# A change to a kernel

A Trainium2 kernel in raw Bass. Each change is traced through the code before it is run; then its result is given, and at the end why.

## The inputs

From the reference program:

~~~python
kernel_name = 'mk_gnn_preln_d2_gnn_r8_076e07'
~~~

The reference program's inputs, by name, type and shape:

~~~text
x: float32 [6250, 256]
src: int32 [100000]
dst: int32 [100000]
edge_type_6: int32 [100000]
node_type_3: int32 [6250]
L0_gnn_Wk: float32 [3, 256, 256]
L0_gnn_bk: float32 [3, 256]
L0_gnn_Wq: float32 [3, 256, 256]
L0_gnn_bq: float32 [3, 256]
L0_gnn_Wv: float32 [3, 256, 256]
L0_gnn_bv: float32 [3, 256]
L0_gnn_Wa: float32 [3, 256, 256]
L0_gnn_ba: float32 [3, 256]
L0_gnn_rel_pri: float32 [6, 4]
L0_gnn_rel_att: float32 [6, 4, 64, 64]
L0_gnn_rel_msg: float32 [6, 4, 64, 64]
L0_gnn_skip: float32 [3]
L0_gnn_ln_g: float32 [3, 256]
L0_gnn_ln_b: float32 [3, 256]
L1_gnn_W: float32 [256, 256]
L1_gnn_att_src: float32 [4, 64]
L1_gnn_att_dst: float32 [4, 64]
L1_gnn_bias: float32 [256]
L1_gnn_gamma: float32 [256]
L1_gnn_beta: float32 [256]
~~~

## The kernel

This version passes the check below. Parts that the changes do not touch are left out, as marked.

~~~python
from contextlib import ExitStack
import concourse.bass as bass
from concourse import mybir
from concourse.alu_op_type import AluOpType as ALU
P = 128
N, D, H, DK, R, T = 6250, 256, 4, 64, 6, 3
E = 100000
NB = -(-N // P)
NP = NB * P
NLAST = N - (NB - 1) * P
SUP = 2 * P
NS = 392
# ... lines 13 to 15 left out
VT = 4
NT = NV // VT
NC = 2 * NV
# ... lines 19 to 24 left out
MSG = D + 2 * H
# ... lines 26 to 38 left out
ds, ts = bass.ds, bass.ts
# ... lines 40 to 42 left out
        self.engine, self.sem, self.n = engine, sem, 0
# ... lines 44 to 51 left out
    def sem(self, name):
        self.sems.append(self.nc.alloc_semaphore(name))
        return self.sems[-1]
# ... lines 55 to 62 left out
        return nc.dram_tensor(name, shape, dt, kind="Internal").ap()
# ... lines 64 to 75 left out
def consts(nc, ctx, ntype, xs):
    def sb(name, shape, dt=F32):
        return ctx.enter_context(nc.sbuf_tensor(name, shape, dt))
# ... lines 79 to 83 left out
    sem = nc.alloc_semaphore("const_done")
# ... lines 85 to 114 left out
def order_nodes(nc, ctx):
    def sb(name, shape, dt=F32):
        return ctx.enter_context(nc.sbuf_tensor(name, shape, dt))
    return dict(tm=sb("tm", [NB, T, P]), posi=sb("tposi", [P, NB], I32), padi=sb("tpadi", [P, PADS], I32), styp=sb("styp", [1, SB], I32))
def order_edges(nc, c, dr, src, dst, etype, o, x, xs):
# ... lines 120 to 123 left out
    with Stage(nc) as tmp:
        def sb(name, shape, dt=F32):
            return tmp.enter_context(nc.sbuf_tensor(name, shape, dt))
        cur = sb("o_cur", [EQ, 3, EC], I32)
        flag = sb("o_flag", [1, 1], I32)
        with Stage(nc) as chk:
# ... lines 130 to 135 left out
            def small(name, shape):
                return chk.enter_context(nc.sbuf_tensor(name, shape, F32))
# ... lines 138 to 154 left out
            with nc.Block() as block:
# ... lines 156 to 180 left out
                def _(dve):
                    step = Chain(dve, s_st)
                    tt, tsc, stt, copy = (nc.vector.tensor_tensor, nc.vector.tensor_scalar, nc.vector.scalar_tensor_tensor, nc.vector.tensor_copy)
# ... lines 184 to 238 left out
def rank_edges(nc, dr, dst, fields, cur, EQ, EC, PC, G, tmp):
    def sb(name, shape, dt=F32):
        return tmp.enter_context(nc.sbuf_tensor(name, shape, dt))
# ... lines 242 to 251 left out
    before = sb("o_before", [EQ, PC])
# ... lines 253 to 318 left out
def edge_tables(nc, ctx, o):
    def keep(name, shape, dt=F32):
        return ctx.enter_context(nc.sbuf_tensor(name, shape, dt))
    return dict(dr=keep("dr", [P, NC]), kvi=keep("kvi", [P, NC], I32), srci=keep("srci", [P, NC], I32),
             same=keep("same", [P, NV]), blk=keep("blk", [1, NV], I32), drrow=keep("drrow", [P, VT, SUP], BF16),
             types=keep("types", [P, NB, T]), firstc=keep("firstc", [P, NC]),
             last=keep("lastvisit", [P, NB], I32), styp=o["styp"])
def prepare_edges(nc, v, c, dr, src, dst, etype, o, xs, mv, scale, shift, weights, given):
# ... lines 327 to 330 left out
    with Stage(nc) as tmp:
        def sb(name, shape, dt=F32):
            return tmp.enter_context(nc.sbuf_tensor(name, shape, dt))
        def sem(name):
            return tmp.sem(name)
# ... lines 336 to 373 left out
        with nc.Block() as block:
# ... lines 375 to 493 left out
                step(nc.vector.tensor_copy(v["blk"][:], bfull[0:1, :]))
# ... lines 495 to 535 left out
                step(nc.vector.tensor_copy(v["types"][:].rearrange("p b t -> p t b"),
                                           psum[:, 0, 0:T * NB].rearrange("p (t b) -> p t b", t=T)))
# ... lines 538 to 556 left out
            def _(pe):
                mm = nc.tensor.matmul
# ... lines 559 to 603 left out
def project(nc, c, dr, v, qs, q_back, weights, a):
    K3 = 65
    W = 2 * D
    with Stage(nc) as tmp:
        def sb(name, shape, dt=F32):
            return tmp.enter_context(nc.sbuf_tensor(name, shape, dt))
        def sem(name):
            return tmp.sem(name)
# ... lines 612 to 616 left out
        hT = sb("hT", [P, 2, 2 * P])
# ... lines 618 to 624 left out
        psT = tmp.enter_context(nc.psum_tensor("psT", [P, 512], F32))
        psKV = tmp.enter_context(nc.psum_tensor("psKV", [P, 512], F32))
        psQ = tmp.enter_context(nc.psum_tensor("psQ", [P, 512], F32))
        psU = tmp.enter_context(nc.psum_tensor("psU", [P, 512], F32))
        psR = tmp.enter_context(nc.psum_tensor("psR", [P, 4, 512], F32))
        w_in = weights["w_in"]
        zero, ready, tr, hT_done, m_done, q_out, kv_out, tr2, kvT_done, id_done = map(sem, (
# ... lines 632 to 637 left out
        LO, HI = 3, 47
        def blk(b):
            return 0 <= b < SB if isinstance(b, int) else True
        def later(b, n=1):
            return b >= n if isinstance(b, int) else True
        def sweep(engine, step):
            def place(n):
                return n, n % 4, n // 4
            for n in range(-1, LO):
                step(lambda d: place(n + d))
            with engine.Fori(0, (HI - LO) // 4) as t:
                for k in range(4):
                    step(lambda d: (t * 4 + (LO + k + d), (LO + k + d) % 4, t + (LO + k + d) // 4))
            for n in range(HI, SB + 1):
                step(lambda d: place(n + d))
        with nc.Block() as block:
# ... lines 654 to 680 left out
                def step(at):
                    if blk(at(3)[0]):
                        rows_in(*at(3))
# ... lines 684 to 711 left out
                def step(at):
                    if blk(at(1)[0]):
                        hidden(*at(1))
                    if blk(at(0)[0]):
                        rows(*at(0))
                    if blk(at(-1)[0]):
                        relations(*at(-1))
                sweep(act, step)
            @block.vector
            def _(dve):
                begin = Chain(dve, sem("pj_begin"))
# ... lines 723 to 747 left out
                def turned(b, m, q):
# ... lines 749 to 761 left out
                def step(at):
                    if blk(at(0)[0]):
                        queries(*at(0))
                    if blk(at(-1)[0]):
                        relations(*at(-1))
                    if blk(at(0)[0]):
                        turned(*at(0))
                    if blk(at(2)[0]):
                        places(*at(2))
# ... lines 771 to 773 left out
            def _(pe):
                mm = nc.tensor.matmul
# ... lines 776 to 783 left out
                def product(b, m, q):
                    if isinstance(b, int):
                        kind = pe.value_load(v["styp"][0:1, b:b + 1], min_val=0, max_val=T - 1)
                    else:
                        if m == LO % 4:
                            pe.load(regs, v["styp"][0:1, ds(b, 4)])
                        kind = pe.snap(regs[(m - LO) % 4], min_val=0, max_val=T - 1)
# ... lines 791 to 808 left out
                def relations(b, m, q):
                    pe.wait_ge(kvT_done, b + 1)
                    for n in range(2):
                        for g in range(2):
# ... lines 813 to 818 left out
                            for u in range(2):
                                k = 4 * n + 2 * g + u
                                half = slice(u * DK, (u + 1) * DK)
                                mm(psR[:, k % 4, 0:R * DK], kvT[half, m % 2, 2 * n + g], rel[half, n, g].rearrange("p r e -> p (r e)"),
                                   start=True, stop=True).then_inc(rel_done[k], 1)
                def step(at):
                    if blk(at(1)[0]):
                        turn(*at(1))
                    if blk(at(0)[0]):
                        product(*at(0))
                    if blk(at(-1)[0]):
                        relations(*at(-1))
                    if blk(at(0)[0]):
                        turn_rows(*at(0))
# ... lines 833 to 836 left out
SLOTS = 4 * GS
NI = NC // SLOTS
def edge_scores(nc, c, dr, v, layer, table, index, node, width, node_in, early):
    L = layer
    vcol = D if L == 0 else 0
    cols = D if L == 0 else 2 * H
    with Stage(nc) as tmp:
        def sb(name, shape, dt=F32):
            return tmp.enter_context(nc.sbuf_tensor(f"{name}{L}", shape, dt))
        def sem(name):
            return tmp.sem(f"{name}{L}")
# ... lines 848 to 855 left out
        psB = tmp.enter_context(nc.psum_tensor(f"psB{L}", [P, 2, 512], F32))
# ... lines 857 to 860 left out
        used, bc_done, off_done, hot_done, dst_done, prod_done, sc_done, sc_kept = map(sem, (
            "used", "bc_done", "off_done", "hot_done", "dst_done", "prod_done", "sc_done", "sc_kept"))
        tr_done, tr_out = map(sem, ("atr_done", "atr_out"))
        wr = [sem("awr0_"), sem("awr1_")]
        NX = CT * (1 + (L == 1))
        with nc.Block() as block:
# ... lines 867 to 895 left out
            def _(pe):
# ... lines 897 to 899 left out
                with pe.Fori(0, NI) as i:
# ... lines 901 to 903 left out
                    def spread_places(t):
                        pe.wait_ge(off_done, i * (SLOTS // 2) + t + 1)
                        row = c["identb"][0:NT, ds(i * (SLOTS // 2 // VT) + t // VT, 1)].to_broadcast([NT, P])
                        nc.tensor.matmul(psB[:, t % 2, 0:SUP], row, v["drrow"][0:NT, t % VT], start=True, stop=True).then_inc(bc_done, 1)
                    spread_places(0)
                    for t in range(SLOTS // 2):
# ... lines 910 to 912 left out
                        for j in range(2):
                            k = 2 * t + j
                            pe.wait_ge(prod_done, i * SLOTS + k + 1)
                            nc.tensor.matmul(psD[:, k % 4, 0:cols], hot[:, t % 2, j * P:(j + 1) * P],
                                             node[:, ds(blk[t], 1)].rearrange("p o d -> p (o d)"), start=True, stop=True).then_inc(dst_done, 1)
# ... lines 918 to 927 left out
            def _(act):
                act.sem_inc(off_done, 2)
                with act.Fori(0, NI) as i:
                    for t in range(SLOTS // 2):
                        V = i * (SLOTS // 2) + t
                        act.wait_ge(bc_done, V + 1)
                        nc.scalar.activation(off[:, t % 2], psB[:, t % 2, 0:SUP], ACT.Abs, bias=c["npiota"][:, 0:1]).then_inc(off_done, 1)
                        act.wait_ge(off_done, V + 3)
                        act.wait_ge(dst_done, 2 * V)
                        nc.scalar.activation(hot[:, t % 2], off[:, t % 2], ACT.Relu, bias=1.0, scale=-1.0).then_inc(hot_done, 1)
            @block.vector
            def _(dve):
# ... lines 940 to 942 left out
                with dve.Fori(0, NI) as i:
# ... lines 944 to 947 left out
                    for k in range(SLOTS):
# ... lines 949 to 956 left out
                        else:
                            nc.vector.tensor_tensor(sc[:, k], rows[:, k, D:D + H], psD[:, k % 4, 0:H], ALU.add).then_inc(sc_done, 1)
                            nc.vector.tensor_copy(own[:, :, ds(K + k, 1)].rearrange("p h o -> p (h o)"), psD[:, k % 4, H:2 * H]).then_inc(prod_done, 1)
# ... lines 960 to 982 left out
def softmax_by_relation(nc, c, dr):
    with Stage(nc) as tmp:
        def sb(name, shape, dt=F32):
            return tmp.enter_context(nc.sbuf_tensor(name, shape, dt))
        def sem(name):
            return tmp.sem(name)
# ... lines 989 to 993 left out
        row = sb("s_row", [1, 2, 2, P])
# ... lines 995 to 998 left out
        psB = tmp.enter_context(nc.psum_tensor("s_psB", [P, 2, 512], F32))
        psF = tmp.enter_context(nc.psum_tensor("s_psF", [P, 512], F32))
        f_in, a_in, s_below, s_ex, s_w, s_out, s_set = map(sem, ("sm_f", "sm_a", "sm_below", "sm_ex", "sm_w", "sm_out", "sm_set"))
        far, mask, same, placed, used, fw_done, bw_done, ended, turned, ran_done, returned, topped = map(sem, (
# ... lines 1003 to 1005 left out
        with nc.Block() as block:
# ... lines 1007 to 1016 left out
            def _(act):
                act.wait_ge(f_in, 16 * (H + 1))
                def masks(n):
                    r = n % R
                    if n:
                        act.wait_ge(placed, min(n, R))
                        act.wait_ge(same, n)
                    nc.scalar.activation(mk[:], rel[:], ACT.Abs, scale=-1.0, bias=c["iota"][:, r:r + 1]).then_inc(far, 1)
                    act.wait_ge(far, n + 1)
                    if n >= 2:
                        act.wait_ge(used, n - 1)
                    nc.scalar.activation(eq[n % 2][:], mk[:], ACT.Relu, bias=1.0, scale=-1.0).then_inc(same, 1)
                    if n < R:
                        nc.scalar.activation(mk[:], mk[:], ACT.Copy, scale=-BIG).then_inc(mask, 1)
# ... lines 1031 to 1034 left out
                nc.scalar.activation(sel[:], rel[:], ACT.Relu, bias=1.0, scale=0.0).then_inc(s_set, 1)
# ... lines 1036 to 1041 left out
            def _(pe):
# ... lines 1043 to 1045 left out
                def ends(n):
# ... lines 1047 to 1051 left out
                    ins.then_inc(turned, 1)
# ... lines 1053 to 1065 left out
            def _(dve):
                step = Chain(dve, sem("sm_steps"))
                tt, tsc, stt, scan = (nc.vector.tensor_tensor, nc.vector.tensor_scalar, nc.vector.scalar_tensor_tensor,
# ... lines 1069 to 1078 left out
                def forward(n):
                    b = n % 2
                    op0, op1, low = (ALU.add, ALU.max, -BIG) if n < R else (ALU.mult, ALU.add, 0.0)
                    if n < R:
                        dve.wait_ge(mask, n + 1)
                        tt(x[b][:], att[:], mk[:], ALU.add).then_inc(placed, 1)
                    else:
                        stt(out=x[b][:], in0=rel[:], scalar=float(n - R), in1=att[:], op0=ALU.is_equal, op1=ALU.mult).then_inc(placed, 1)
# ... lines 1087 to 1089 left out
                def backward(n):
                    b = n % 2
                    op0, low = (ALU.add, -BIG) if n < R else (ALU.mult, 0.0)
                    if n >= 2:
                        dve.wait_ge(turned, n - 1)
# ... lines 1095 to 1099 left out
                def rows(n):
                    b = n % 2
                    op0, op1, low = (ALU.add, ALU.max, -BIG) if n < R else (ALU.mult, ALU.add, 0.0)
                    dve.wait_ge(turned, n + 1)
                    nc.vector.tensor_copy(row[:, b].rearrange("o k p -> o (k p)"), psE[0:1, b, 0:2 * P]).then_inc(taken, 1)
# ... lines 1105 to 1107 left out
                    scan(ran[0:1, b, 0, 1:P + 1], flag[0:1, 0], row[0:1, b, 0], low, op0, op1).then_inc(ran_done, 1)
                    scan(ran[0:1, b, 1, 0:P][:, ::-1], flag[0:1, 1][:, ::-1], row[0:1, b, 1][:, ::-1], low, op0, op1).then_inc(ran_done, 1)
                def total(n, ahead=None):
# ... lines 1111 to 1113 left out
                    nc.vector.tensor_copy(back[:, b], psB[:, b, 0:2]).then_inc(topped, 1)
                    dve.wait_ge(topped, 3 * n + 1)
                    stt(out=x[b][:], in0=pf[:], scalar=back[:, b, 0:1], in1=x[b][:], op0=op0, op1=op1).then_inc(topped, 1)
                    dve.wait_ge(topped, 3 * n + 2)
                    stt(out=x[b][:], in0=sf[:], scalar=back[:, b, 1:2], in1=x[b][:], op0=op0, op1=op1).then_inc(topped, 1)
# ... lines 1119 to 1145 left out
                step(nc.vector.reciprocal(sel[:], sel[:]))
                tt(att[:], att[:], sel[:], ALU.mult).then_inc(s_w, 1)
def sum_messages(nc, c, dr, v, layer, weights, nh, acc):
    L = layer
    width = D + nh
    V8 = SLOTS // 2
    with Stage(nc) as tmp:
        def sb(name, shape, dt=F32):
            return tmp.enter_context(nc.sbuf_tensor(f"{name}{L}", shape, dt))
        def sem(name):
            return tmp.sem(f"{name}{L}")
# ... lines 1157 to 1168 left out
        w_tr, w_out, ww_done, hot_done, far_done, last_hot, m_done, run_done, kept = map(sem, (
            "w_tr", "w_out", "ww_done", "vhot_done", "vfar_done", "vhot_last", "m_done", "run_done", "sum_kept"))
        NG = SLOTS // GS
        def weigh(engine, ops, i, g):
            engine.wait_ge(loaded[g], 16 * (i + 1))
            engine.wait_ge(m_done, i * V8 + 2 * g + 2)
            ops.tensor_tensor(
                wv[:, g * GS:(g + 1) * GS, 0:D].rearrange("p k (h d) -> p k h d", h=H),
                rows[:, g * GS:(g + 1) * GS].rearrange("p k (h d) -> p k h d", h=H),
                w[:, ts(i * NG + g, GS), 0:H].unsqueeze(3).to_broadcast([P, GS, H, DK]), ALU.mult).then_inc(wv_done[g % 2], 1)
        with nc.Block() as block:
            @block.sync
            def _(sp):
# ... lines 1182 to 1185 left out
                with sp.Fori(0, NI) as i:
                    for g in range(NG):
                        sp.wait_ge(wv_done[g % 2], i * (NG // 2) + g // 2 + 1)
                        o = dr["val"].rearrange("(i k p) d -> i p k d", k=GS, p=P)[ds(i * NG + g, 1)]
                        sp.dma_start(rows[:, g * GS:(g + 1) * GS], o.rearrange("o p k d -> (o p) k d")).then_inc(loaded[g], 16)
            @block.scalar
            def _(act):
                act.sem_inc(kept, V8)
                act.wait_ge(w_out, CT)
                def beside(i, g):
                    act.wait_ge(m_done, i * V8 + 2 * g + 2)
                    nc.scalar.copy(wv[:, g * GS:(g + 1) * GS, D:width], w[:, ts(i * NG + g, GS)]).then_inc(ww_done, 1)
                regs = [act.alloc_register(f"sblk{t}") for t in range(4)]
                def keep(i, visits):
                    if visits[0] % 4 == 0:
                        act.load(regs, v["blk"][0:1, ds(i * V8 + visits[0], 4)])
                    for t in visits:
# ... lines 1203 to 1206 left out
                        nc.scalar.copy(acc[:, ds(blk, 1)].rearrange("p o d -> p (o d)"), run[:, t]).then_inc(kept, 1)
                def places(i):
                    g = NG - 1
                    for k in range(GS):
                        ins = nc.scalar.activation(far[:, k], c["iota"][:], ACT.Abs, scale=-1.0, bias=v["dr"][:, ds(i * SLOTS + (g * GS + k), 1)])
# ... lines 1212 to 1214 left out
                    nc.scalar.activation(hot[:, g * GS:(g + 1) * GS], far[:], ACT.Relu, bias=1.0, scale=-1.0).then_inc(last_hot, 1)
# ... lines 1216 to 1225 left out
                with act.Fori(1, NI) as i:
# ... lines 1227 to 1229 left out
            def _(pool):
                pool.sem_inc(wv_done[1], NG // 2)
                pool.wait_ge(w_out, CT)
                with pool.Fori(0, NI) as i:
# ... lines 1234 to 1237 left out
            def _(pe):
# ... lines 1239 to 1246 left out
                with pe.Fori(0, NI) as i:
# ... lines 1248 to 1260 left out
            def _(dve):
# ... lines 1262 to 1269 left out
                def add(i, t):
# ... lines 1271 to 1274 left out
                    nc.vector.scalar_tensor_tensor(out=run[:, t, 0:width], in0=run[:, (t - 1) % V8, 0:width], scalar=v["same"][:, ds(V, 1)],
                                                   in1=psM[:, t % 4, 0:width], op0=ALU.mult, op1=ALU.add).then_inc(run_done, 1)
                def places(i, g):
                    dve.wait_ge(m_done, i * V8 + 2 * g + 2)
                    nc.vector.tensor_tensor(hot[:, g * GS:(g + 1) * GS], c["iota"][:].unsqueeze(1).to_broadcast([P, GS, P]),
                                            v["dr"][:, ts(i * NG + g, GS)].unsqueeze(2).to_broadcast([P, GS, P]),
# ... lines 1281 to 1290 left out
                        elif not first:
                            for t in range(4, V8):
                                add(i - 1, t)
                turn(0, True)
                with dve.Fori(1, NI) as i:
                    turn(i)
                for t in range(V8 - 4, V8):
                    add(NI - 1, t)
# ... lines 1299 to 1304 stand in the diff
        def sem(name):
            return tmp.sem(name)
        wa = sb("wa", [P, 2, T, D])
        w = sb("wlin", [P, 2, W1])
        wT = sb("w1T", [P, 2, D])
        am = sb("attm", [P, 2, 2 * H])
        raw = sb("l_raw", [96, 3 * D])
        rest = sb("l_rest", [96, 3 * D])
        mid = sb("l_mid", [96, 3 * D], BF16)
# ... lines 1314 to 1323 stand in the diff
        z = sb("l_z", [P, D])
        y = sb("l_y", [P, D])
        b1, b2 = sb("l_b1", [P, 6]), sb("l_b2", [P, 6])
        m1, m2 = sb("l_m1", [P, 2, 2]), sb("l_m2", [P, 2, 2])
        d1, d2 = sb("l_d1", [P, 2]), sb("l_d2", [P, 2])
        r1, r2, f2 = sb("l_r1", [P, 2]), sb("l_r2", [P, 2]), sb("l_f2", [P, 2])
        hT1 = sb("l_hT1", [P, 2 * P])
        out = sb("l_out", [P, 2, ROW1])
        node = sb("node", [P, NB, 2 * H])
        score = sb("l_score", [P, NB, 2 * H])
        part = sb("nodepart", [P, NB, SPL, 2 * H], BF16)
        psA, psB, psC, psT, psU, psP = (tmp.enter_context(nc.psum_tensor(n, [P, 512], F32))
# ... lines 1336 to 1348 stand in the diff
        def later(b):
            return b > 0 if isinstance(b, int) else True
        def sweep(engine, step):
            for j in range(-1, LO):
                step(j, j % 2, j // 2)
            with engine.Fori(0, (HI - LO) // 2) as i:
                step(i * 2 + LO, LO % 2, i + LO // 2)
                step(i * 2 + (LO + 1), (LO + 1) % 2, i + (LO + 1) // 2)
            for j in range(HI, NB + 4):
                step(j, j % 2, j // 2)
        def col(t, b):
            return t[:, ds(b, 1)]
        def row(t, b):
            return t[:, ds(b, 1), 0:D].rearrange("p o d -> p (o d)")
        with nc.Block() as block:
            @block.sync
            def _(sp):
                sp.dma_start(gate[:], a['L0_gnn_skip'].rearrange("(o t) -> o t", o=1).to_broadcast([P, T])).then_inc(gt, 16)
                sp.dma_start(w[:, :, 0:D], a['L1_gnn_W'].rearrange("(g p) d -> p g d", p=P)).then_inc(w_in, 16)
                for t in range(T):
                    sp.dma_start(wa[:, :, t], a['L0_gnn_Wa'][t].rearrange("(g p) d -> p g d", p=P)).then_inc(w_in, 16)
                sp.wait_ge(zero, 3)
                for s in range(SPL):
                    for n, t in enumerate((a['L0_gnn_ba'], a['L0_gnn_ln_g'], a['L0_gnn_ln_b'])):
                        sp.dma_start(raw[32 * s:32 * s + T, n * D:(n + 1) * D], t).then_inc(w_in, 16)
                    sp.dma_start(kinds[32 * s:32 * s + T], dr["typeb"].rearrange("t (b p) -> t b p", p=P)).then_inc(w_in, 16)
                for n, t in enumerate((a['L1_gnn_att_src'], a['L1_gnn_att_dst'])):
# ... lines 1376 to 1388 stand in the diff
                sp.wait_ge(kept[1], 16 * (NB // 2 + 1))
            @block.gpsimd
            def _(pool):
# ... lines 1392 to 1406 stand in the diff
                        nc.gpsimd.tensor_tensor(xh[:, q], row(xs, b), hn[:, q], ALU.add).then_inc(xh_done, 1)
                    b, q = j - 2, par
# ... lines 1409 to 1421 stand in the diff
                        act.wait_ge(tr1, b + 1)
                        if later(b):
                            act.wait_ge(p_done, b)
                        nc.scalar.copy(hT1[:], psU[:, 0:2 * P]).then_inc(hT1_done, 1)
                    b, q = j + 1, (par + 1) % 2
# ... lines 1427 to 1434 stand in the diff
                        nc.scalar.activation(d1[:, q:q + 1], m1[:, q, 1:2], ACT.Sqrt, bias=c["eps"][:, 0:1]).then_inc(sq1, 1)
                    b, q = j - 3, (par + 1) % 2
                    if blk(b):
                        act.wait_ge(p_done, b + 1)
                        if isinstance(b, int):
                            if b >= 2:
                                act.wait_ge(kept[q], 16 * (b // 2))
                        else:
                            act.wait_ge(kept[q], 16 * (half - 2 + par))
                        nc.scalar.copy(score[:, ds(b, 1)].rearrange("p o n -> p (o n)"), psP[:, D:W1])
                        nc.scalar.copy(out[:, q], psP[:, 0:ROW1]).then_inc(out_done, 1)
                    b, q = j - 2, par
                    if blk(b):
                        act.wait_ge(x_done, M2 * (b + 1))
                        nc.scalar.activation(d2[:, q:q + 1], m2[:, q, 1:2], ACT.Sqrt, bias=c["eps"][:, 0:1]).then_inc(sq2, 1)
                        act.wait_ge(norm2, 2 * (b + 1))
                        if later(b) and later(b - 1):
                            act.wait_ge(sum_done, b - 1)
                        nc.scalar.activation(h1[:, q], x1[:, q], ACT.Relu, bias=f2[:, q:q + 1], scale=r2[:, q:q + 1]).then_inc(h1_done, 1)
                    b, q = j + 1, (par + 1) % 2
                    if blk(b):
                        if later(b) and later(b - 1):
                            act.wait_ge(mix, M1 * (b - 1))
# ... lines 1458 to 1463 stand in the diff
                mm = nc.tensor.matmul
                pe.wait_ge(w_in, 16 * (1 + T + 4 * SPL + 2 * H))
                for g, o_ in enumerate((psA, psB)):
                    for u in range(2):
                        ins = nc.tensor.transpose(o_[:, u * P:(u + 1) * P], w[:, u, g * P:(g + 1) * P], c["ident"][:])
                    ins.then_inc(wt, 1)
                pe.wait_ge(wt_out, 2)
                for u in range(2):
                    for g in range(2):
                        ins = mm(psC[:, u * 2 * H:(u + 1) * 2 * H], wT[:, g, u * P:(u + 1) * P], am[:, g], start=(g == 0), stop=(g == 1))
                ins.then_inc(watt, 1)
                def turn(b, q):
                    if later(b):
                        pe.wait_ge(hT_done, b)
                    pe.wait_ge(copied, b + 1)
                    for g in range(2):
# ... lines 1480 to 1495 stand in the diff
                    mm(psC[:], kinds[0:K3, ds(b, 1)].rearrange("k o p -> k (o p)"), gb[0:K3, D:3 * D], start=True, stop=True).then_inc(c_done, 1)
                def step(j, par, half):
                    b, q = j + 1, (par + 1) % 2
                    if blk(b):
                        turn(b, q)
                    b = j - 3
                    if blk(b):
                        pe.wait_ge(hT1_done, b + 1)
                        if later(b):
                            pe.wait_ge(out_done, b)
                        for g in range(2):
                            ins = mm(psP[:, 0:W1], hT1[:, g * P:(g + 1) * P], w[:, g], start=(g == 0), stop=(g == 1))
                        ins.then_inc(p_done, 1)
                    if blk(j - 1):
                        gains(j - 1)
                    if blk(j):
                        update(j, par)
                    b, q = j - 2, par
                    if blk(b):
                        pe.wait_ge(h1_done, b + 1)
                        if later(b):
                            pe.wait_ge(hT1_done, b)
                        for g in range(2):
                            ins = nc.tensor.transpose(psU[:, g * P:(g + 1) * P], h1[:, q, g * P:(g + 1) * P], c["ident"][:])
                        ins.then_inc(tr1, 1)
                pe.wait_ge(ready, 1)
                sweep(pe, step)
            @block.vector
            def _(dve):
                begin = Chain(dve, sem("l_begin"))
                tt, tsc, stt = nc.vector.tensor_tensor, nc.vector.tensor_scalar, nc.vector.scalar_tensor_tensor
                dve.wait_ge(gt, 17)
                begin(tsc(gate[:], gate[:], 1.0, None, ALU.add))
                begin(nc.vector.reciprocal(gate[:], gate[:]))
                begin(nc.vector.memset(al[:], 0.0))
                for t in range(T):
                    begin(tsc(tb[:], v["types"][:, :, t], gate[:, t:t + 1], None, ALU.mult))
                    begin(tt(al[:], al[:], tb[:], ALU.add))
                begin(tsc(om[:], al[:], -1.0, 1.0, ALU.mult, ALU.add))
                begin(tsc(has[:], acc[:, :, D], 0.5, None, ALU.is_gt))
                begin(tsc(no[:], has[:], -1.0, 1.0, ALU.mult, ALU.add))
# ... lines 1537 to 1548 stand in the diff
                begin(nc.vector.tensor_copy(gb[:], raw[:]))
                begin(tt(rest[:], raw[:], gb[:], ALU.subtract))
                begin(nc.vector.tensor_copy(mid[:], rest[:]))
                begin(nc.vector.tensor_copy(gb[32:64], rest[32:64]))
                begin(tt(rest[:], rest[:], mid[:], ALU.subtract))
                begin(nc.vector.tensor_copy(gb[64:96], rest[64:96]))
                dve.wait_ge(watt, 1)
                nc.vector.tensor_copy(w[:, :, D:W1], psC[:, 0:4 * H].rearrange("p (g n) -> p g n", g=2)).then_inc(ready, 1)
                dve.wait_ge(ready, 1)
                def mixed(b, q):
# ... lines 1559 to 1576 stand in the diff
                    n = M3 * b
                    dve.wait_ge(sq1, b + 1)
                    nc.vector.reciprocal(r1[:, q:q + 1], d1[:, q:q + 1]).then_inc(scaled, 1)
                    dve.wait_ge(scaled, n + 1)
                    tt(r1[:, q:q + 1], r1[:, q:q + 1], col(has, b), ALU.mult).then_inc(scaled, 1)
                    dve.wait_ge(scaled, n + 2)
                    if later(b):
                        dve.wait_ge(x_done, M2 * (b - 1) + 2)
                    tsc(z[:], o[:, q], m1[:, q, 0:1], r1[:, q:q + 1], ALU.subtract, ALU.mult).then_inc(scaled, 1)
                def residual(b, q):
                    n = M2 * b
                    dve.wait_ge(c_done, b + 1)
                    dve.wait_ge(scaled, M3 * (b + 1))
                    tt(y[:], z[:], psC[:, 0:D], ALU.mult).then_inc(x_done, 1)
                    dve.wait_ge(x_done, n + 1)
                    dve.wait_ge(xh_done, b + 1)
                    tt(z[:], y[:], xh[:, q], ALU.add).then_inc(x_done, 1)
                    dve.wait_ge(x_done, n + 2)
                    if later(b) and later(b - 1):
                        dve.wait_ge(sum_done, b - 1)
                    stt(out=x1[:, q], in0=psC[:, D:2 * D], scalar=col(has, b), in1=z[:], op0=ALU.mult, op1=ALU.add).then_inc(x_done, 1)
                    dve.wait_ge(x_done, n + 3)
                    dve.sem_inc(turned, 1)
                    nc.vector.bn_stats(b2[:], x1[:, q]).then_inc(x_done, 1)
                    dve.wait_ge(x_done, n + 4)
                    dve.sem_inc(turned, 1)
                    nc.vector.bn_aggr(m2[:, q], b2[:]).then_inc(x_done, 1)
                def second_norm(b, q):
                    n = 2 * b
                    dve.wait_ge(sq2, b + 1)
                    if later(b) and later(b - 1):
                        dve.wait_ge(h1_done, b - 1)
                    nc.vector.reciprocal(r2[:, q:q + 1], d2[:, q:q + 1]).then_inc(norm2, 1)
                    dve.wait_ge(norm2, n + 1)
                    stt(out=f2[:, q:q + 1], in0=m2[:, q, 0:1], scalar=-1.0, in1=r2[:, q:q + 1], op0=ALU.mult, op1=ALU.mult).then_inc(norm2, 1)
                def step(j, par, half):
                    if blk(j):
                        mixed(j, par)
                    if blk(j - 1):
                        residual(j - 1, (par + 1) % 2)
                    if blk(j):
                        first_norm(j, par)
                    if blk(j - 1):
                        second_norm(j - 1, (par + 1) % 2)
                sweep(dve, step)
# ... lines 1622 to 1625 left out
                step_(stt(out=node[:, :, H:2 * H], in0=node[:, :, H:2 * H], scalar=SLOPE, in1=node[:, :, H:2 * H], op0=ALU.mult, op1=ALU.max))
# ... lines 1627 to 1640 left out
def attend_layer1(nc, c, dr, v):
    with Stage(nc) as tmp:
        def sb(name, shape, dt=F32):
            return tmp.enter_context(nc.sbuf_tensor(name, shape, dt))
        def sem(name):
            return tmp.sem(name)
# ... lines 1647 to 1680 left out
        init, hotT_done, dst_done, z_done, zt_done, fw_done, bw_done, row_done = map(sem, (
            "g_init", "g_hotT_d", "g_dst", "g_zd", "g_zt", "g_fwd", "g_bwd", "g_row"))
        cf_done, cb_done, seed, back_done, bk_in, top_done, mt_done, d_done, df_done, exp_done, fx_done = map(sem, (
            "g_cf", "g_cb", "g_seed", "g_backd", "g_bkin", "g_topd", "g_mt", "g_dd", "g_df", "g_exp", "g_fxd"))
        en_done, own_done, f_done, ff_done, rs_done, hot_done, far_done, wt_done, wv_done, sum_done, run_done, col = map(sem, (
# ... lines 1686 to 1694 left out
        with nc.Block() as block:
# ... lines 1696 to 1706 left out
            def _(sp):
# ... lines 1708 to 1712 left out
                def nodes(i):
                    if i >= 2:
                        sp.wait_ge(dst_done, NGRP * (i - 1))
                    sp.dma_start(drow[:, i % 2], dst[i].to_broadcast([P, CH * P])).then_inc(nd_in[i % 2], 16)
                    for u in range(2):
                        sp.load(regs, v["blk"][0:1, CV * i + 4 * u:CV * i + 4 * u + 4])
                        for k in range(4):
                            at = sp.snap(regs[k], min_val=0, max_val=NB - 1)
                            sp.dma_start(ndt[:, i % 2, 4 * u + k], dr["nodeb"][ds(at, 1)].rearrange("o p d -> (o p) d")).then_inc(nd_in[i % 2], 16)
                def row_flags(i):
# ... lines 1723 to 1727 left out
                    sp.dma_start(ends[:, i % 2, 0, :, 1:CS], last[0, i].unsqueeze(1).to_broadcast([1, H, CH])).then_inc(fl_in[i % 2], 16)
                    sp.dma_start(ends[:, i % 2, 1, :, 0:CH], last[1, i].unsqueeze(1).to_broadcast([1, H, CH])).then_inc(fl_in[i % 2], 16)
# ... lines 1730 to 1749 left out
            def _(act):
                def places_of_edges(i, g):
                    n = NGRP * i + g
                    for k in range(GRP):
                        K = i * CH + g * GRP + k
                        ins = nc.scalar.activation(far[:, n % 2, k], c["iota"][:], ACT.Abs, scale=-1.0, bias=v["dr"][:, K:K + 1])
# ... lines 1756 to 1762 left out
                    nc.scalar.activation(hot[:, g * GRP:(g + 1) * GRP], far[:, n % 2], ACT.Relu, bias=1.0, scale=-1.0).then_inc(hot_done, 1)
# ... lines 1764 to 1788 left out
            def _(pe):
                ident = c["ident"]
                def expand(i, g):
                    if g == 0:
                        pe.wait_ge(nd_in[i % 2], 16 * (CV + 1) * (i // 2 + 1))
                        pe.wait_ge(hotT_done, i + 1)
                        if i:
                            pe.wait_ge(col, 3 * i - 2)
# ... lines 1797 to 1865 left out
            def _(dve):
                tt, tsc, stt, scan = (nc.vector.tensor_tensor, nc.vector.tensor_scalar, nc.vector.scalar_tensor_tensor,
# ... lines 1868 to 1880 left out
                def scores(i):
# ... lines 1882 to 1887 left out
                    nc.vector.tensor_reduce(e[:, i % 2], psD[:].rearrange("p t s n -> p t n s"), AX.X, ALU.add).then_inc(col, 1)
                    dve.wait_ge(col, 3 * i + 1)
                    tt(mine, rows[:, b, :, D:ROW1], mine, ALU.add).then_inc(col, 1)
                    dve.wait_ge(col, 3 * i + 2)
                    stt(out=mine, in0=mine, scalar=SLOPE, in1=mine, op0=ALU.mult, op1=ALU.max).then_inc(col, 1)
                    dve.wait_ge(col, 3 * i + 3)
# ... lines 1894 to 1910 left out
                def run_max(i):
# ... lines 1912 to 1916 left out
                    stt(out=top[:], in0=flg[:, i % 2, 2], scalar=back[:, 0:1], in1=bw[:], op0=ALU.add, op1=ALU.max).then_inc(top_done, 1)
                    dve.wait_ge(top_done, 2 * i + 1)
                    stt(out=top[:], in0=flg[:, i % 2, 3], scalar=back[:, 1:2], in1=top[:], op0=ALU.add, op1=ALU.max).then_inc(top_done, 1)
                def below_max(i):
# ... lines 1921 to 1924 left out
                    tt(dl[:].rearrange("p t (n h) -> p t n h", h=H), e[:, i % 2].rearrange("p t (n h) -> p t n h", h=H),
                       maxT.unsqueeze(2).to_broadcast([P, CH, 2, H]), ALU.subtract).then_inc(d_done, 1)
# ... lines 1927 to 1932 left out
                def own_weights(i):
                    b = i % NBUF
                    dve.wait_ge(exp_done, i + 1)
                    tt(rows[:, b, :, ROW1:MSG], rows[:, b, :, ROW1:MSG],
                       v["firstc"][:, i * CH:(i + 1) * CH].unsqueeze(2).to_broadcast([P, CH, H]), ALU.mult).then_inc(own_done, 1)
# ... lines 1938 to 1940 left out
                def weigh(i, g):
# ... lines 1942 to 1945 left out
                    tt(out, out, w.unsqueeze(3).to_broadcast([P, GRP, H, DK]), ALU.mult).then_inc(wv_done, 1)
# ... lines 1947 to 1955 left out
                def add(i, t):
# ... lines 1957 to 1963 left out
                    stt(out=run[:, t], in0=before, scalar=v["same"][:, V:V + 1], in1=psM[:, V % 4, 0:MSG], op0=ALU.mult, op1=ALU.add).then_inc(run_done, 1)
# ... lines 1965 to 2005 left out
def finish(nc, c, dr, v, xs, a, out):
    with Stage(nc) as tmp:
        def sb(name, shape, dt=F32):
            return tmp.enter_context(nc.sbuf_tensor(name, shape, dt))
        def sem(name):
            return tmp.sem(name)
        acc = sb("facc", [P, NB, MSG])
# ... lines 2013 to 2020 left out
        col = sb("fcol", [P, D])
# ... lines 2022 to 2027 left out
        w_in, first, own_w, t1_done, h_done, start_sum, mid, sums, sq_done, sq_sum, root_in, root, ready = map(sem, (
# ... lines 2029 to 2036 left out
        with nc.Block() as block:
# ... lines 2038 to 2108 left out
            def _(dve):
                step = Chain(dve, st)
                tt, tsc, stt = nc.vector.tensor_tensor, nc.vector.tensor_scalar, nc.vector.scalar_tensor_tensor
# ... lines 2112 to 2127 left out
                def scaled(b):
# ... lines 2129 to 2184 left out
def program(nc, out, a):
    with ExitStack() as ctx:
        def sb(name, shape, dt=F32):
            return ctx.enter_context(nc.sbuf_tensor(name, shape, dt))
        dr = scratch(nc)
# ... lines 2190 to 2195 left out
        scale = sb("scale", [P, NB])
# ... lines 2197 to 2199 left out
        with nc.sbuf_tensor("early", [P, EARLY_ROOM], F32) as early:
            weights = projection_weights(nc, early)
            prepare_edges(nc, v, c, dr, src, dst, etype, places, xs, mv, scale, shift, weights, a)
            with nc.sbuf_tensor("qs", [P, NB, D], F32) as qs:
# ... lines 2204 to 2206 left out
        with nc.sbuf_tensor("acc", [P, NB, MSG], F32) as acc:
# ... lines 2208 to 2225 left out
~~~

## The check

Each version is built for the chip and then run in the instruction-level simulator with its race detector on. The run must end, and the outputs must be finite and agree with the reference within bounds. A version can fail by a data race, a semaphore race, a deadlock, NaN or inf, wrong values, a read of memory that it has not written, or a refusal by the build. The simulator fills memory that was never written with NaN and refuses most reads of bytes that still belong to an earlier tile.

## Change 1, to the kernel above

~~~diff
--- before.py
+++ after.py
@@ -1299,6 +1299,7 @@
 def node_layer(nc, c, dr, v, xs, acc, scale, shift, a):
     W1 = D + 2 * H
     K3 = 64 + T
+    MB = 8
     with Stage(nc) as tmp:
         def sb(name, shape, dt=F32):
             return tmp.enter_context(nc.sbuf_tensor(name, shape, dt))
@@ -1314,10 +1315,11 @@
         gb = sb("l_gb", [96, 3 * D], BF16)
         kinds = sb("l_kinds", [96, NB, P], BF16)
         gate = sb("gate", [P, T])
-        al, om, has, no, tb = (sb(n, [P, NB]) for n in ("l_al", "l_om", "l_has", "l_no", "l_tb"))
-        ct = sb("l_ct", [P, T, NB])
+        al, om, has, no, tb, inv = (sb(n, [P, NB]) for n in ("l_al", "l_om", "l_has", "l_no", "l_tb", "l_inv"))
         hks, hkb, hns, hnb = (sb(n, [P, NB]) for n in ("l_hks", "l_hkb", "l_hns", "l_hnb"))
         hT = sb("l_hT", [P, 2, 2 * P])
+        hTm = sb("l_hTm", [P, 2, T, 2 * P])
+        mask = sb("l_mask", [P, MB, T, P], BF16)
         msg = sb("l_msg", [P, 2, D])
         x1 = sb("l_x1", [P, 2, D])
         hk, hn, xh, o, h1 = (sb(n, [P, 2, D]) for n in ("l_hk", "l_hn", "l_xh", "l_o", "l_h1"))
@@ -1336,13 +1338,14 @@
                                         for n in ("l_psA", "l_psB", "l_psC", "l_psT", "l_psU", "l_psP"))
         zero, w_in, gt, pre, wt, wt_out, watt, watt_out, ready = map(sem, (
             "l_zero", "l_w_in", "l_gate", "l_pre", "l_wt", "l_wto", "l_watt", "l_watto", "l_ready"))
-        copied, turned = sem("l_copied"), sem("l_turned")
-        tr, hT_done, a_done, b_done, c_done, mix, sq1, scaled, x_done = map(sem, (
-            "l_tr", "l_hTd", "l_a", "l_b", "l_c", "l_mix", "l_sq1", "l_scaled", "l_x"))
+        copied, turned, masked = sem("l_copied"), sem("l_turned"), sem("l_masked")
+        mask_in = [sem(f"l_mask{k}_") for k in range(MB)]
+        tr, hT_done, a_done, c_done, mix, sq1, scaled, x_done = map(sem, (
+            "l_tr", "l_hTd", "l_a", "l_c", "l_mix", "l_sq1", "l_scaled", "l_x"))
         sq2, norm2, h1_done, tr1, hT1_done, p_done, out_done, hk_done, xh_done, sum_done, part_done = map(sem, (
             "l_sq2", "l_norm2", "l_h1d", "l_tr1", "l_hT1d", "l_p", "l_outd", "l_hkd", "l_xhd", "l_sumd", "l_part"))
         kept = [sem("l_kept0"), sem("l_kept1")]
-        M1, M2, M3 = 6, 5, 3
+        M1, M2, M3 = 3, 5, 3
         LO, HI = 5, 47
         def blk(b):
             return 0 <= b < NB if isinstance(b, int) else True
@@ -1376,13 +1379,20 @@
                     for hd in range(H):
                         u = hd % 2
                         sp.dma_start(am[u * DK:(u + 1) * DK, hd // 2, n * H + hd:n * H + hd + 1], t[hd].rearrange("(d o) -> d o", o=1)).then_inc(w_in, 16)
+                kinds_of = dr["typeb"].rearrange("(o t) (b p) -> b o t p", o=1, p=P)
+                def mask_rows(b):
+                    if b >= MB:
+                        sp.wait_ge(masked, T * (b - MB + 1))
+                    sp.dma_start(mask[:, b % MB], kinds_of[b].to_broadcast([P, T, P])).then_inc(mask_in[b % MB], 16)
                 def store(b, par):
                     sp.wait_ge(out_done, b + 1)
                     sp.dma_start(dr["x1t"][ts(b, P), :], out[:, par]).then_inc(kept[par], 16)
-                with sp.Fori(0, NB // 2) as i:
-                    store(i * 2, 0)
-                    store(i * 2 + 1, 1)
-                store(NB - 1, 0)
+                for b in range(MB):
+                    mask_rows(b)
+                for b in range(NB):
+                    store(b, b % 2)
+                    if b + MB < NB:
+                        mask_rows(b + MB)
                 sp.wait_ge(part_done, 1)
                 sp.dma_start(dr["nodeb"].rearrange("b p d -> p b d"), part[:].rearrange("p b s n -> p b (s n)")).then_inc(kept[1], 16)
                 sp.wait_ge(kept[0], 16 * (NB // 2 + 1))
@@ -1392,15 +1402,18 @@
                 nc.gpsimd.memset(am[:], 0.0).then_inc(zero, 1)
                 nc.gpsimd.memset(raw[:], 0.0).then_inc(zero, 1)
                 nc.gpsimd.memset(kinds[:], 0.0).then_inc(zero, 1)
-                def copy(b, q):
-                    if later(b) and later(b - 1):
-                        pool.wait_ge(tr, b - 1)
-                    nc.gpsimd.tensor_copy(msg[:, q], row(acc, b)).then_inc(copied, 1)
+                def masks(b, q):
+                    pool.wait_ge(mask_in[b % MB], 16 * (b // MB + 1))
+                    pool.wait_ge(hT_done, b + 1)
+                    if b >= 2:
+                        pool.wait_ge(a_done, b - 1)
+                    for t in range(T):
+                        nc.gpsimd.tensor_tensor(hTm[:, q, t].rearrange("p (g n) -> p g n", g=2), hT[:, q].rearrange("p (g n) -> p g n", g=2),
+                                                mask[:, b % MB, t].unsqueeze(1).to_broadcast([P, 2, P]), ALU.mult).then_inc(masked, 1)
                 def step(j, par, half):
-                    if blk(j + 2):
-                        copy(j + 2, par)
                     b, q = j + 1, (par + 1) % 2
                     if blk(b):
+                        masks(b, q)
                         pool.wait_ge(hk_done, b + 1)
                         if later(b) and later(b - 1):
                             pool.wait_ge(x_done, M2 * (b - 2) + 2)
@@ -1409,13 +1422,17 @@
                     if blk(b):
                         pool.wait_ge(h1_done, b + 1)
                         nc.gpsimd.tensor_tensor(row(xs, b), x1[:, q], h1[:, q], ALU.add).then_inc(sum_done, 1)
-                copy(0, 0)
-                sweep(pool, step)
+                for j in range(-1, NB + 4):
+                    step(j, j % 2, j // 2)
             @block.scalar
             def _(act):
                 act.wait_ge(gt, 16)
                 nc.scalar.activation(gate[:], gate[:], ACT.Exp, scale=-1.0).then_inc(gt, 1)
                 act.wait_ge(pre, 1)
+                def message(b, q):
+                    if later(b) and later(b - 1):
+                        act.wait_ge(tr, b - 1)
+                    nc.scalar.activation(msg[:, q], row(acc, b), ACT.Copy, scale=col(inv, b)).then_inc(copied, 1)
                 def step(j, par, half):
                     b, q = j - 3, (par + 1) % 2
                     if blk(b):
@@ -1427,8 +1444,10 @@
                     if blk(b):
                         act.wait_ge(tr, b + 1)
                         if later(b) and later(b - 1):
-                            act.wait_ge(b_done, b - 1)
+                            act.wait_ge(masked, (b - 1) * T)
                         nc.scalar.copy(hT[:, q], psT[:, 0:2 * P]).then_inc(hT_done, 1)
+                    if blk(j + 2):
+                        message(j + 2, par)
                     b, q = j - 1, (par + 1) % 2
                     if blk(b):
                         act.wait_ge(mix, M1 * (b + 1))
@@ -1458,6 +1477,7 @@
                             act.wait_ge(xh_done, b - 1)
                         nc.scalar.activation(hk[:, q], row(xs, b), ACT.Relu, bias=col(hkb, b), scale=col(hks, b))
                         nc.scalar.activation(hn[:, q], row(xs, b), ACT.Relu, bias=col(hnb, b), scale=col(hns, b)).then_inc(hk_done, 1)
+                message(0, 0)
                 sweep(act, step)
             @block.tensor
             def _(pe):
@@ -1480,16 +1500,14 @@
                         ins = nc.tensor.transpose(psT[:, g * P:(g + 1) * P], msg[:, q, g * P:(g + 1) * P], c["ident"][:])
                     ins.then_inc(tr, 1)
                 def update(b, q):
-                    pe.wait_ge(hT_done, b + 1)
-                    if later(b):
-                        pe.wait_ge(mix, M1 * (b - 1) + 4)
-                    for g in range(2):
-                        ins = mm(psA[:], hT[:, q, g * P:(g + 1) * P], wa[:, g, 0:2].rearrange("p t d -> p (t d)"), start=(g == 0), stop=(g == 1))
-                    ins.then_inc(a_done, 1)
-                    for g in range(2):
-                        mm(psB[:, 0:D], hT[:, q, g * P:(g + 1) * P], wa[:, g, 2], start=(g == 0), stop=(g == 1))
-                    kind = kinds[0:K3, ds(b, 1)].rearrange("k o p -> k (o p)")
-                    mm(psB[:, D:2 * D], kind, gb[0:K3, 0:D], start=True, stop=True).then_inc(b_done, 1)
+                    if later(b) and later(b - 1):
+                        pe.wait_ge(mix, M1 * (b - 2) + 1)
+                    half = psA[:, q * D:(q + 1) * D]
+                    for t in range(T):
+                        pe.wait_ge(masked, b * T + (t + 1))
+                        for g in range(2):
+                            mm(half, hTm[:, q, t, g * P:(g + 1) * P], wa[:, g, t], start=(t == 0 and g == 0), stop=False)
+                    mm(half, kinds[0:K3, ds(b, 1)].rearrange("k o p -> k (o p)"), gb[0:K3, 0:D], start=False, stop=True).then_inc(a_done, 1)
                 def gains(b):
                     if later(b):
                         pe.wait_ge(x_done, M2 * (b - 1) + 3)
@@ -1537,12 +1555,9 @@
                 begin(tt(hks[:], om[:], scale[:], ALU.mult))
                 begin(tt(hkb[:], om[:], shift[:], ALU.mult))
                 begin(tt(hns[:], no[:], scale[:], ALU.mult))
+                begin(tsc(tb[:], acc[:, :, D], 1.0, None, ALU.max))
+                begin(nc.vector.reciprocal(inv[:], tb[:]))
                 tt(hnb[:], no[:], shift[:], ALU.mult).then_inc(pre, 1)
-                begin(tsc(tb[:], acc[:, :, D], 1.0, None, ALU.max))
-                begin(nc.vector.reciprocal(tb[:], tb[:]))
-                begin(tt(tb[:], tb[:], al[:], ALU.mult))
-                for t in range(T):
-                    begin(tt(ct[:, t], tb[:], v["types"][:, :, t], ALU.mult))
                 for g, i_ in enumerate((psA, psB)):
                     dve.wait_ge(wt, g + 1)
                     nc.vector.tensor_copy(wT[:, g], i_[:, 0:D]).then_inc(wt_out, 1)
@@ -1559,18 +1574,11 @@
                     n = M1 * b
                     dve.wait_ge(hk_done, b + 1)
                     dve.wait_ge(a_done, b + 1)
-                    stt(out=o[:, q], in0=psA[:, 0:D], scalar=col(ct[:, 0], b), in1=hk[:, q], op0=ALU.mult, op1=ALU.add).then_inc(mix, 1)
+                    stt(out=o[:, q], in0=psA[:, q * D:(q + 1) * D], scalar=col(al, b), in1=hk[:, q], op0=ALU.mult, op1=ALU.add).then_inc(mix, 1)
                     dve.wait_ge(mix, n + 1)
-                    stt(out=o[:, q], in0=psA[:, D:2 * D], scalar=col(ct[:, 1], b), in1=o[:, q], op0=ALU.mult, op1=ALU.add).then_inc(mix, 1)
-                    dve.wait_ge(mix, n + 2)
-                    dve.wait_ge(b_done, b + 1)
-                    stt(out=o[:, q], in0=psB[:, 0:D], scalar=col(ct[:, 2], b), in1=o[:, q], op0=ALU.mult, op1=ALU.add).then_inc(mix, 1)
-                    dve.wait_ge(mix, n + 3)
-                    stt(out=o[:, q], in0=psB[:, D:2 * D], scalar=col(al, b), in1=o[:, q], op0=ALU.mult, op1=ALU.add).then_inc(mix, 1)
-                    dve.wait_ge(mix, n + 4)
                     dve.sem_inc(turned, 1)
                     nc.vector.bn_stats(b1[:], o[:, q]).then_inc(mix, 1)
-                    dve.wait_ge(mix, n + 5)
+                    dve.wait_ge(mix, n + 2)
                     dve.sem_inc(turned, 1)
                     nc.vector.bn_aggr(m1[:, q], b1[:]).then_inc(mix, 1)
                 def first_norm(b, q):
~~~

### Trace

1. Hunks in order.
   - `MB = 8`: mask ring depth.
   - Buffers: `ct` goes; `inv`, `hTm` [P,2,T,256] fp32 and `mask` [P,8,T,P] bf16 arrive.
   - Semaphores: `b_done` goes; `masked` and eight `mask_in` arrive; M1 goes from 6 to 3.
   - SP: loads mask rows from `dr["typeb"]`, and stores are unrolled.
   - Pool: `copy` becomes `masks`, and the sweep is unrolled.
   - ACT: `message` writes `msg` scaled by `inv`; the `hT` reuse wait moves from `b_done` to `masked`.
   - PE: `update` accumulates seven matmuls into half `q` of the single bank `psA`; `psB` leaves the sweep.
   - DVE setup: `inv` is made before `pre`.
   - DVE `mixed`: one `stt` instead of four.

2. Is the arithmetic still the same? Before, each type product was scaled by `ct = al * inv * types`, and the bias product by `al`. Now `msg` is multiplied by `inv`, the type mask is applied to the transposed columns (nodes), bias rows from `kinds` join the same sum, and `scalar=col(al, b)` multiplies the whole. The two agree up to rounding.

3. Who writes `inv` before ACT reads it? `begin(nc.vector.reciprocal(inv[:], tb[:]))` stands before the `hnb` product that increments `pre`, and it goes through `begin`. Chain's body is left out, but the setup values made through `begin` rely on its order. ACT executes `act.wait_ge(pre, 1)` before `message(0, 0)`. `acc` is finished before this stage. The scale operand is a [P,1] fp32 column, which the Trainium skill's ScalarE page allows as a per-partition pointer.

4. Mask ring. Rows 0..7 are loaded up front. After `store(0)`, row 8 waits `masked >= 3*(8-8+1) = 3`, which is all three reads of row 0. The last is row 48, loaded after store 40: slot 0, `masked >= 123`, rows 0..40 done. Pool waits `16 * (b // MB + 1)`: 16 for row 0, 32 for row 8, 112 for row 48. Slot 0 receives 7 loads, so 112 is reachable, and each slot semaphore has one load in flight. Could row 8 come too late? `store(0)` needs `out_done` 1, from ACT at j=3, while mask 8 is first needed at Pool j=7. No cycle arises there.

5. `hT` and `hTm` reuse. ACT copies `hT(b)` after `masked >= (b-1)*T`, so masks 0..b-2 are done, which covers the previous user of slot q. Pool writes `hTm[:, q]` after `a_done >= b-1`, so update(b-2) is complete. PE reads type t after `masked >= b*T+t+1`. At b=0 these are 1, 2, 3; at b=20, 61, 62, 63; at b=48, 145, 146, 147, and the total is 147. Closed by `pe.wait_ge(masked, b * T + (t + 1))`.

6. `msg`: `message(b)` waits `tr >= b-1`, so turn(b-2) has read the slot. `turn(b)` waits `copied >= b+1`. The dynamic part covers j 5..46, so j+2 is at most 48; at j=47 block 49 is skipped by `blk`. Forty-nine messages are issued in all.

7. Deadlock, middle trip j=20. ACT `hT(21)` needs `masked` 60 (Pool step 18) and `tr` 22 (PE step 20, `turn(21)`). PE step 19 before it needs masks(19) (Pool step 18) and, through `gains(18)`, residual(17) (DVE step 18), which follows mixed(18). Mixed(18) needs update(18), PE step 18, masks(18), Pool step 17. Pool step 18's `xh(19)` waits for residual(17). Every edge goes back in steps, so no cycle is found. M1 = 3 matches the three `mix` increments per block.

8. SP ends with `kept[0]` at 25 stores and `kept[1]` at 24 stores plus the nodeb write, so 400 each. This equals `16 * (NB // 2 + 1)`.

9. Pool operands: fp32 `hT`, bf16 `mask` broadcast over the middle dimension, fp32 output, all in SBUF. No PSUM is touched. Growth is 6144 + 6144 + 196 − 588 bytes, about 11.6 KiB; the total cannot be formed from the printed lines.

10. `psA` is [P,512] fp32, exactly one 2 KiB bank, now used as two halves. Does the second group's first matmul harm the other half? It clears written-bits over the bank but no data. Groups run one after another on PE, so the earlier one is already closed and only read. No loss of sums.

11. Can PE write one half while DVE reads the other? The Trainium skill's PSUM page says that a TensorE write and a VectorE read of one bank and quadrant collide even at disjoint columns. The new wait `mix >= M1*(b-2)+1` frees only the same half, from mixed(b-2). Mixed(b-1) reads the other half.

12. Is there an indirect order? In PE step j, `gains(j-1)` precedes `update(j)` and, for j-1 ≥ 1, waits `x_done >= M2*(j-2)+3`, from residual(j-2). DVE step j-1 issues mixed(j-1) first, and waits on its own `mix` counts before residual(j-2). So for j ≥ 2, update(j) follows mixed(j-1). For j=20: `x_done >= 93`, residual(18), after mixed(19). The middle and last trips are closed.

13. The first trip, j=1: `gains(0)` has no wait because `later(0)` is false. `update(1)` has no mix wait because `later(b) and later(b - 1)` is false. Its only gate is `masked >= 4`. That comes from Pool masks(1), which waits `mask_in` 16 and `hT_done` 2, after masks(0) and `xh(0)`. ACT reaches `hT(1)` at step 0, where the mix wait for block −1 is skipped. PE's `turn(2)` needs `hT_done` 2 and `copied` 3, neither behind `mix`. So nothing orders `update(1)` writing columns 256..511 against mixed(0) reading columns 0..255.

14. Can they meet in time? Mixed(0) starts when update(0) raises `a_done`. After update(0), PE does only two transposes and one `gains` product, a few hundred nanoseconds, then `update(1)`, if masks(1) type 0 is done. Pool began that work while PE was still in update(0)'s last type. An overlap with a 256-column DVE read is plausible. The earlier `mix >= M1*(b-1)+4` held `update(1)` until mixed(0) had finished, and that is what has gone.

15. Weighing: data waits, rings, counts and arithmetic close. The one open place is the `psA` bank at block 1, where PE writes and DVE reads without an order. The bytes are disjoint, so it shows only as a bank conflict, and a checker looking only at bytes or only at actual overlap could let it by. The forecast is a PSUM bank conflict, at the start of the node sweep.

Verdict before the run: it fails with a data race (chance of passing: 42 in 100).

### Result

The version failed with a data race.

~~~text
PsumBankConflict: PSUM bank conflict (core 0): DVE READ(l_psA) and the earlier PE WRITE(l_psA) both use PSUM bank 0, partitions 0-31, and nothing orders them: the earlier instruction is PE instruction #3409 and engine DVE is only synchronized with PE instructions through #3399.
Prior Instruction I-9957 :  PE Matmult out=[dt.float32@l_psA_set+256:[[512, 128], [1, 256]]] in=[dt.bfloat16@l_gb_set:[[768, 67], [1, 256]], dt.bfloat16@l_kinds_set+128:[[6272, 67], [1, 128]]] start_tensor_calc=False stop_tensor_calc=True tile_size=(128, 128) tile_position=(0, 0)  update:S[l_a]++1
Current Instruction I-10277 : DVE TensorScalarPtr wait:S[l_a]>=1 out=[dt.float32@l_o_set:[[512, 128], [1, 256]]] in=[dt.float32@l_psA_set:[[512, 128], [1, 256]], dt.float32@l_al_set:[[49, 128], [1, 1]], dt.float32@l_hk_set:[[512, 128], [1, 256]]] op0=AluOpType.mult reverse0=False op1=AluOpType.add reverse1=False apply_transpose=False is_tensor_scalar_addr=False is_scalar_tensor_tensor=True is_tensor_tensor_scan=False negate_second_output=False  update:S[l_mix]++1
~~~

## Trying a fix

Step 13 found it: PE #3409 is `update(1)`'s bias matmul into `psA+256`; DVE's read is `mixed(0)` of `psA+0`, ordered only through #3399. Moving odd blocks to idle `psB` separates the banks.

~~~diff
--- before.py
+++ after.py
@@ -1503,5 +1503,5 @@
                     if later(b) and later(b - 1):
                         pe.wait_ge(mix, M1 * (b - 2) + 1)
-                    half = psA[:, q * D:(q + 1) * D]
+                    half = (psA, psB)[q][:, 0:D]
                     for t in range(T):
                         pe.wait_ge(masked, b * T + (t + 1))
@@ -1575,5 +1575,5 @@
                     dve.wait_ge(hk_done, b + 1)
                     dve.wait_ge(a_done, b + 1)
-                    stt(out=o[:, q], in0=psA[:, q * D:(q + 1) * D], scalar=col(al, b), in1=hk[:, q], op0=ALU.mult, op1=ALU.add).then_inc(mix, 1)
+                    stt(out=o[:, q], in0=(psA, psB)[q][:, 0:D], scalar=col(al, b), in1=hk[:, q], op0=ALU.mult, op1=ALU.add).then_inc(mix, 1)
                     dve.wait_ge(mix, n + 1)
                     dve.sem_inc(turned, 1)
~~~

Neighbouring blocks now use different banks, and the wait `mix >= M1 * (b - 2) + 1` guards reuse of each. The setup read of `psB` precedes `wt_out`, for which PE waits before the sweep. No count or allocation changes. The remaining risk is a later fault hidden by this early stop, in the mask ring, the Pool order or a left-out line; the printed waits for these close. Chance of passing: 87 in 100.

The patched version passed the check.

The run confirms that nothing else in the change fails this check; the patched version was not run on a chip. The patch cures the fault and drops no part of the change. It gives up only that the sweep leaves `psB` free. It leaves only `update(1)` free to run beside the previous block's PSUM read: from block 2 the wait in `gains` already puts `update(b)` behind the read in `mixed(b-1)`. A wait in `update` for `mix >= M1 * (b - 1) + 1` from block 1 on would also mend it.

## Why change 1 failed

The deciding rule, from the message and the Trainium skill's PSUM page, is that a conflict goes by bank and quadrant, not by bytes. Before the change, `mix >= M1 * (b - 1) + 4` held from block 1 on, so each `update` followed the previous block's PSUM reads. By that page a chip would be harmed if the two overlap in time: an error, with wrong values in the read. No run printed here shows whether they overlap on a chip.

The trace in hindsight. The forecast was right. Steps 11 to 13 decided it: the same-half wait, then the unguarded first trip.

Step 13 is false in "Its only gate is `masked >= 4`": `update(1)` also waits for 5 and 6, and the named bias product follows 6. Step 14 is false in "until mixed(0) had finished": count 4 came after its PSUM reads, while its last increment was 6. Step 7 is false in "Every edge goes back in steps": `hT(21)` in ACT step 20 waits for `turn(21)` in PE step 20, and `mixed(18)` in DVE step 18 for `update(18)` in PE step 18, so these edges stay within a step.

Step 14's claim of when Pool began was a guess. Step 3 rested on Chain's left-out body.

The first result settles step 15's doubt: the checker objects to disjoint columns of one bank. The pass of the patched version agrees with the trace's finding that rings, counts and arithmetic close. The other recounted figures (123, 112, 147, 93, 400) hold.

To carry over. When a change splits one PSUM bank into two buffers for PE writes and DVE reads, check the order against the reader of the other half, above all on the first trips where guards are skipped.
